# Row-mixed paged sliding-window attention layer with rotary embeddings and adapters

A Trainium2 kernel in raw Bass, and a series of changes to it. Each change is traced through the code, then its result is given.

Five engine queues run side by side and are ordered only by the named semaphores and, on Pool and DVE, by a `Chain` that waits on its own marks. A first phase loads weights and indices, copies the open cache blocks to `d_new`, and then walks 32 tiles two at a time: PE mixes rows and projects, ACT evacuates and squares, DVE normalises and rotates, and Pool builds mixing weights and scatters new key and value rows. A second phase walks 16 groups of 8 sequences: Pool gathers cached and patched blocks and copies masks, PE forms scores and products, ACT takes exponentials, and DVE takes maxima, transposes and adds. Many buffers are paired by parity, and a reuse is held, directly or through other counts or the queue's own order, until the earlier reader is done. SP stores each finished tile once `y` counts it.

## The inputs

The reference program's inputs, by name, type and shape:

~~~text
x: float32 [128, 32, 256]
itok_B_0_7: int32 [128]
itok_B_1_198: int32 [128]
itok_Bx257_0_4111: int32 [128, 257]
itok_B_37_3939: int32 [128]
itok_B_0_6: int32 [128]
L0_cond_weights: float32 [8, 32, 32]
L1_cond_weights: float32 [200, 32, 32]
L2_cond_Wq: float32 [256, 256]
L2_cond_Wk: float32 [128, 256]
L2_cond_Wv: float32 [128, 256]
L2_cond_Wo: float32 [256, 256]
L2_cond_q_norm_scale: float32 [32]
L2_cond_k_norm_scale: float32 [32]
L2_cond_k_blocks: float32 [4112, 4, 16, 32]
L2_cond_v_blocks: float32 [4112, 4, 16, 32]
L3_cond_W: float32 [256, 256]
L3_cond_A: float32 [8, 16, 256]
L3_cond_Bm: float32 [8, 256, 16]
L3_cond_scalings: float32 [8]
~~~

## The kernel

This version passes the check below. Parts that the changes do not touch are left out, as marked.

~~~python
from contextlib import ExitStack
import numpy as np
import concourse.bass as bass
from concourse import mybir
ALU = mybir.AluOpType
ACT = mybir.ActivationFunctionType
F32 = mybir.dt.float32
BF16 = mybir.dt.bfloat16
I32 = mybir.dt.int32
AX_X = mybir.AxisListType.X
P = 128
SEQS = 128
ROWS = 32
FEAT = 256
TILES = 32
PAIRS = TILES // 2
SPT = 4
HEADS, KVH, HD = 8, 4, 32
BLOCK = 16
BLKW = KVH * BLOCK * HD
NBLOCKS = 16 * 257
SLOTS = 257
WINDOW = 128
WB = 11
WS = 12
SPG = 8
GROUPS = SEQS // SPG
GR = SPG * WS
KEYS = WB * BLOCK
HALF = KEYS // 2
ENT = 3 * SEQS
FIRST_ENT = WINDOW // BLOCK
SKIP = 65536
ADAPTERS, RANK = 8, 16
UNITS = 12
UNITS_AT = ((0, 1), (2, 3), (4, 5), (6, 7), (8,), (9,), (10,), (11,))
NEG = -1.0e30
EPS = 1e-6
MAGIC = 12582912.0
TWO_PI = 6.283185307179586
# ... lines 41 to 44 left out
    def __init__(self, engine, sem):
        self.engine, self.sem, self.base, self.n = engine, sem, 0, 0
    def mark(self, instruction):
        instruction.then_inc(self.sem, 1)
        self.n += 1
    def wait(self):
        self.engine.wait_ge(self.sem, self.base + self.n)
    def link(self, instruction):
        self.mark(instruction)
        self.wait()
    def start(self, base):
        self.base, self.n = base, 0
def spread(ap, axis, n):
    ap = ap.unsqueeze(axis)
    shape = list(ap.shape)
    shape[axis] = n
    return ap.broadcast_to(shape)
def drop(ap):
    return ap.rearrange("p o n -> p (o n)")
def wait_from(engine, sem, value):
    if isinstance(value, int) and value <= 0:
        return
    engine.wait_ge(sem, value)
def build(nc, x, subj, cond, table, lens, adapt, w0, w1, wq, wk, wv, wo, qns, kns, kblk, vblk,
          w3, la, lb, lsc, out):
    with ExitStack() as ctx:
        ctx.enter_context(nc.allow_non_contiguous_dma(reason="index columns and adapter factors"))
        def sb(name, shape, dt=F32):
            return ctx.enter_context(nc.sbuf_tensor(name, shape, dt))
        def sem(name):
            return ctx.enter_context(nc.semaphore(name))
        def dram(name, shape, dt=F32):
            return nc.dram_tensor(name, shape, dt).ap()
        d_mix = dram("mix_scratch", [2, SEQS, ROWS * ROWS])
        d_ent = dram("entry_scratch", [SEQS, 3])
        d_win = dram("window_scratch", [2, SEQS, WS], I32)
        d_row = dram("row_scratch", [SEQS, ROWS], I32)
        d_new = dram("new_scratch", [ENT * BLOCK, 2 * KVH * HD])
        xres = sb("xres", [P, TILES, FEAT])
        qtres = sb("qtres", [P, TILES, 256])
# ... lines 85 to 88 left out
        region = r1[:, 0:2 * 4096].rearrange("p (a n) -> p a n", a=2)
        rp = sb("rope", [P, TILES * 4 * HD])
        rope = rp[:].rearrange("p (t w d) -> p t w d", w=4, d=HD)
        ident = sb("ident", [P, P])
        wqkvT = sb("wqkvT", [P, 2, 512])
# ... lines 94 to 98 left out
        bdmask = sb("bdmask", [P, SPT, ROWS])
        maskA = sb("maskA", [96, SEQS, ROWS], BF16)
        maskB = sb("maskB", [96, BLOCK, WB], BF16)
        mask4 = sb("mask4", [96, 2, SPT, P], BF16)
        admask = sb("admask", [P, SEQS])
        rowidx = sb("rowidx", [P, TILES], I32)
        winidx = sb("winidx", [GR, 2, GROUPS], I32)
        rowcol = sb("rowcol", [P, 2], I32)
        wincol = sb("wincol", [GR, 2], I32)
        kT = r1[:, 0:2 * 1536].rearrange("p (u o r) -> p u o r", u=2, r=GR)
        vT = r1[:, 3072:3072 + SPG * KEYS].rearrange("p (b k) -> p b k", b=SPG)
# ... lines 110 to 112 left out
        def tmp(n, dt=F32):
            a = q1[:, used[0]:used[0] + n]
            used[0] += n
            return a if dt == F32 else a.bitcast(dt)
        eqall = tmp(WB * ENT)
        blk_bc = tmp(ENT)
        e_plus = tmp(ENT)
        v_upper = tmp(ENT)
        v_lower = tmp(ENT)
        rel = tmp(SLOTS)
        tabf = tmp(SLOTS)
        junk = tmp(SLOTS)
        tabi = tmp(SLOTS, I32)
        leni = sb("leni", [P, 1], I32)
        remi = sb("remi", [P, 1], I32)
        len_rem = sb("len_rem", [P, 2, SEQS])
        lens_bc = len_rem[:, 0].bitcast(I32)
        rem_bci = len_rem[:, 1].bitcast(I32)
        lent = sb("lent", [P, TILES], I32)
        adapt_bc = sb("adapt_bc", [P, SEQS], I32)
        mixi = sb("mixi", [P, 2], I32)
        sc_bc = sb("sc_bc", [P, ADAPTERS])
        ns_bc = sb("ns_bc", [P, 2, HD])
        idf = sb("idf", [P, 24])
        rem_bc = sb("rem_bc", [P, SEQS])
        len_f = sb("len_f", [P, SEQS])
        start_bc = sb("start_bc", [P, SEQS])
        blkw = sb("blkw", [P, WS])
        entf = sb("entf", [P, WS])
        enti = sb("enti", [P, 3], I32)
        own = sb("own", [P, 3])
        later = sb("later", [P, 2, 3])
        ub, lo = later[:, 0], later[:, 1]
        difs = sb("difs", [P, 3, 2])
        tok = sb("tok", [P, 12, ROWS])
        rows_i = sb("rows_i", [P, ROWS], I32)
        win_i = sb("win_i", [P, 2, WS], I32)
        pidx = sb("pidx", [P, 4], I32)
        pf = sb("pf", [P, 4])
        ad_f = sb("ad_f", [P, SEQS])
        kmt = sb("kmt", [64, ROWS])
        negk = sb("negk", [P, 1])
# ... lines 155 to 158 left out
        pos = sb("pos", [P, TILES])
        nscale = sb("nscale", [P, 2, 2, HD])
        halfpi = sb("halfpi", [P, 1])
        gates = sb("gates", [1, 4])
# ... lines 163 to 168 left out
        wqkv_raw = wraw[:, 0:1024].rearrange("p (o f) -> p o f", o=4)
        wo_raw = wraw[:, 1024:1536].rearrange("p (o f) -> p o f", o=2)
        w3_raw = wraw[:, 1536:2048].rearrange("p (o f) -> p o f", o=2)
        la_raw = wraw[:, 2048:2304]
        lb_raw = wraw[:, 2304:2560].rearrange("p (c n) -> p c n", c=2)
        mix_raw = r1[:, 2048:4096].rearrange("p (l n) -> p l n", l=2)
        wbd = sb("wbd", [P, 2, 2, SPT * ROWS])
        x1s = sb("x1s", [P, 2, FEAT])
        x2s = sb("x2s", [P, 2, FEAT])
        x2T = sb("x2T", [P, 2, 2, P])
        early = sb("early", [P, 4, 2, 384])
        sq, qn, rc, rs = (early[:, k] for k in range(4))
        ss = sb("ss", [P, 2, 12])
        sd = sb("sd", [P, 2, 12])
        ri = sb("ri", [P, 2, 12])
        stage = sb("stage", [P, 2, 512])
        vnew = len_rem[:]
        qbd = rp[:, 0:2048].rearrange("p (a b c q) -> p a b c q", a=2, b=SPT, c=2)
        prob = rp[:, 2048:2048 + 4 * KEYS].rearrange("p (a c k) -> p a c k", a=2, c=2)
        negm = sb("negm", [P, 2, 2])
        sums = sb("sums", [P, 2, SPT, 2])
        rinv = sb("rinv", [P, SPT, 2])
        probT = rp[0:HALF, 3072:4096].rearrange("p (a h c q) -> p a h c q", a=2, h=2, c=2)
        e1 = early[:].rearrange("p a b n -> p (a b n)")
        osb = e1[:, 0:256].rearrange("p (c b d) -> p c b d", c=2, b=SPT)
        oT = e1[:, 256:512].rearrange("p (c n) -> p c n", c=2)
        x3s = e1[:, 512:768]
        x3T = e1[:, 768:1024].rearrange("p (c n) -> p c n", c=2)
        xam = e1[:, 1024:1152]
        ys = e1[:, 1152:1664].rearrange("p (a n) -> p a n", a=2)
        ps = [ctx.enter_context(nc.psum_tensor(f"bank{i}", [P, 512], F32)) for i in range(8)]
# ... lines 200 to 204 left out
        s = {n: sem(n) for n in (
            "ld_mix", "ld_idx", "ld_w", "ld_x", "ld_x_rest", "consts", "maskA", "mix_gather", "mix_store", "mix_load",
            "ent_out", "ent_bc", "win_out", "win_in", "row_out", "row_in", "ent_idx", "angles", "trig",
            "blk_in0", "blk_in1", "blk_re", "blk_st0", "blk_st1", "wt_pe", "wt_ev", "pool_chain", "dve_chain",
            "wbd", "l0", "x1", "l1", "x2", "xcopy", "xt", "xte", "qkv", "square", "sumsq", "root", "norm",
            "swap", "roped", "vcopy", "qt", "qte", "scat0", "scat1", "vrow",
            "raw_v", "raw_k", "patched",
            "scores", "negmax", "expd", "pt", "pte", "pv", "unit", "unite", "qbd", "oev", "oT", "win_idx", "row_idx", "turned", "mask4", "qzero", "masks",
            "wo", "x3", "x3t", "x3te", "xa", "xam", "l3", "y", "out0", "out1")}
        s_scat = [s["scat0"], s["scat1"]]
        s_out = [s["out0"], s["out1"]]
        s_blk_in, s_blk_st = [s["blk_in0"], s["blk_in1"]], [s["blk_st0"], s["blk_st1"]]
        N_IDX, N_W = 11, 17
        X_FIRST = 6
        d_new_blocks = d_new.rearrange("(b s t) n -> s b (t n)", s=3, t=BLOCK)
        d_patched = d_new.rearrange("(e t) n -> e (t n)", t=BLOCK)
        kflat = kblk.rearrange("n g t d -> n (g t d)")
        vflat = vblk.rearrange("n g t d -> n (g t d)")
        def col(v):
            return v.rearrange("(b o) -> b o", o=1)
        def bcast(v, n):
            return v.partition_broadcast(n)
        block = ctx.enter_context(nc.Block())
        @block.sync
        def _(sp):
            sp.dma_start(mixi[:, 0:1], col(subj)).then_inc(s["ld_mix"], 16)
            sp.dma_start(mixi[:, 1:2], col(cond)).then_inc(s["ld_mix"], 16)
            il = s["ld_idx"]
            sp.dma_start(leni[:], col(lens)).then_inc(il, 16)
            sp.dma_start(tabi, table).then_inc(il, 16)
            sp.dma_start(lens_bc, bcast(lens, P)).then_inc(il, 16)
            for b in range(SPT):
                sp.dma_start(lent[32 * b:32 * b + 32, :],
                             lens.rearrange("(t b) -> b t", b=SPT)[b].partition_broadcast(ROWS)).then_inc(il, 16)
            sp.dma_start(adapt_bc[:], bcast(adapt, P)).then_inc(il, 16)
            sp.dma_start(sc_bc[:], bcast(lsc, P)).then_inc(il, 16)
            sp.dma_start(ns_bc[:, 0, :], bcast(qns, P)).then_inc(il, 16)
            sp.dma_start(ns_bc[:, 1, :], bcast(kns, P)).then_inc(il, 16)
            wl = s["ld_w"]
            sp.dma_start(la_raw, la.rearrange("a r f -> (a r) f")).then_inc(wl, 16)
            for o in range(2):
                for h in range(KVH):
                    sp.dma_start(wqkv_raw[HD * h:HD * h + HD, o, :],
                                 wq[HD * (2 * h + o):HD * (2 * h + o) + HD, :]).then_inc(wl, 16)
                sp.dma_start(wo_raw[:, o, :], wo[P * o:P * o + P, :]).then_inc(wl, 16)
                sp.dma_start(w3_raw[:, o, :], w3[P * o:P * o + P, :]).then_inc(wl, 16)
                sp.dma_start(lb_raw[:, o, :].rearrange("p (a r) -> p a r", a=ADAPTERS),
                             lb[:, P * o:P * o + P, :].rearrange("a o r -> o a r")).then_inc(wl, 16)
            sp.dma_start(wqkv_raw[:, 2, :], wk).then_inc(wl, 16)
            sp.dma_start(wqkv_raw[:, 3, :], wv).then_inc(wl, 16)
            x_rows = x.rearrange("(t b) c f -> (b c) t f", b=SPT)
            sp.dma_start(xres[:, 0:X_FIRST, :], x_rows[:, 0:X_FIRST, :]).then_inc(s["ld_x"], 16)
            sp.wait_ge(s["mix_gather"], 32)
            sp.dma_start(d_mix.rearrange("l b n -> b l n"), mix_raw).then_inc(s["mix_store"], 16)
            sp.wait_ge(s["ent_idx"], 1)
            sp.dma_start(d_ent, blkw[:, FIRST_ENT:FIRST_ENT + 3]).then_inc(s["ent_out"], 16)
            sp.wait_ge(s["mix_store"], 16)
# ... lines 262 to 266 left out
            for e in range(3):
                if e == 2:
                    sp.dma_start(xres[:, X_FIRST:TILES, :], x_rows[:, X_FIRST:TILES, :]).then_inc(s["ld_x_rest"], 16)
                sp.wait_ge(s["blk_re"], 2 * e + 2)
                sp.dma_start(d_new_blocks[e], region[:, (e + 1) % 2, :]).then_inc(s_blk_st[(e + 1) % 2], 16)
            sp.wait_ge(s["row_idx"], 1)
            sp.dma_start(d_row, rows_i[:]).then_inc(s["row_out"], 16)
# ... lines 274 to 280 left out
            def store(m, par):
                sp.wait_ge(s["y"], m + 1)
                sp.dma_start(out.rearrange("(t b) c f -> t (b c) f", b=SPT)[bass.ds(m, 1)].rearrange("t p f -> p (t f)"),
                             ys[:, par, :]).then_inc(s_out[par], 16)
            with sp.Fori(0, TILES // 2) as i:
                store(i * 2, 0)
                store(i * 2 + 1, 1)
# ... lines 288 to 290 left out
        def _(pool):
            ch = Chain(pool, s["pool_chain"])
            g = nc.gpsimd
            kw = dict(allow_small_or_imprecise_dtypes=True)
# ... lines 295 to 322 left out
            gates_set.then_inc(s["consts"], 1)
            pool.wait_ge(s["consts"], 1)
            ch.mark(g.iota(negk[64:96, :], pattern=[[0, 1]], base=0, channel_multiplier=-1, **kw))
            ch.link(g.affine_select(out=maskB[64:96], in_=maskB[64:96], compare_op=ALU.not_equal, fill=NEG, base=0,
                                    pattern=[[0, BLOCK], [1, WB]], channel_multiplier=-1))
            g.memset(gates[:], 0.0).then_inc(s["masks"], 1)
            pool.wait_ge(s["ld_mix"], 32)
            for l, w in ((0, w0), (1, w1)):
                g.indirect_dma_start(mix_raw[:, l, :], None, w.rearrange("n c d -> n (c d)"),
                                     bass.IndirectOffsetOnAxis(ap=mixi[:, l:l + 1], axis=0),
                                     bounds_check=w.shape[0] - 1, oob_is_err=False).then_inc(s["mix_gather"], 16)
            pool.wait_ge(s["ent_idx"], 1)
            def entry_gather(e):
                for kv, src in enumerate((kflat, vflat)):
                    g.indirect_dma_start(blk_raw[:, e % 2, kv, :], None, src,
                                         bass.IndirectOffsetOnAxis(ap=enti[:, e:e + 1], axis=0),
                                         bounds_check=NBLOCKS - 1, oob_is_err=False).then_inc(s_blk_in[e % 2], 16)
            entry_gather(0)
            pool.wait_ge(s["wt_pe"], 5)
            entry_gather(1)
            def gate():
                ch.wait()
                ch.mark(g.tensor_tensor(gates[0:1, 0:1], gates[0:1, 1:2], gates[0:1, 2:3], ALU.add))
            def mix_weights(n, j):
                wait_from(pool, s["l1"], n - 1)
                g.tensor_tensor(wbd[:, j].rearrange("p l (b d) -> p l b d", b=SPT),
                                spread(mixw[:, :, bass.ds(n, 1), :].rearrange("p l o d -> p l (o d)"), 2, SPT),
                                spread(bdmask[:], 1, 2), ALU.mult).then_inc(s["wbd"], 1)
            def swap(n, j):
                pool.wait_ge(s["norm"], n + 1)
                wait_from(pool,  s["roped"], n - 1)
                src = qn[:, j, :].rearrange("p (h u d) -> p h u d", u=2, d=16)
                dst = rs[:, j, :].rearrange("p (h u d) -> p h u d", u=2, d=16)
# ... lines 356 to 360 left out
            def scatter(n, j, first):
                if not first:
                    pool.wait_ge(s_scat[j], (n - j) * 8)
                ch.link(g.tensor_copy(rowcol[:, j:j + 1], rowidx[:, bass.ds(n, 1)]))
                pool.wait_ge(s["roped"], n + 1)
                pool.wait_ge(s["vrow"], n + 1)
                gate()
                g.indirect_dma_start(d_new, bass.IndirectOffsetOnAxis(ap=rowcol[:, j:j + 1], axis=0),
                                     stage[:, j, 256:512], None, bounds_check=ENT * BLOCK - 1, oob_is_err=False
                                     ).then_inc(s_scat[j], 16)
            def part2(i, first, weights):
                for j in range(2):
                    swap(i * 2 + j, j)
                if weights:
                    for j in range(2):
                        mix_weights(i * 2 + 6 + j, j)
                if first:
                    pool.wait_ge(s["row_in"], 16)
                    pool.wait_ge(s_blk_st[0], 16)
                    pool.wait_ge(s_blk_st[1], 32)
                for j in range(2):
                    scatter(i * 2 + j, j, first)
            pool.wait_ge(s["blk_re"], 2)
            entry_gather(2)
            pool.wait_ge(s["mix_load"], 32)
            for n in range(4):
                mix_weights(n, n % 2)
            def masks(m, par, first):
                if not first:
                    pool.wait_ge(s["scores"], m * 4 - 4)
                g.tensor_copy(mask4[:, par].rearrange("p b (r t) -> p b r t", r=4),
                              spread(maskA[:, bass.ds(m * SPT, SPT), :], 2, 4)).then_inc(s["mask4"], 1)
            def columns(grp):
                ch.link(g.tensor_copy(wincol[:], winidx[:, :, bass.ds(grp, 1)].rearrange("p k o -> p (k o)")))
                gate()
            def from_cache(grp):
                for kv, src, done in ((1, vflat, s["raw_v"]), (0, kflat, s["raw_k"])):
                    g.indirect_dma_start(blk_raw[0:GR, 0, kv, :], None, src,
                                         bass.IndirectOffsetOnAxis(ap=wincol[:, 0:1], axis=0),
                                         bounds_check=NBLOCKS - 1, oob_is_err=False).then_inc(done, 16)
            def from_patched(grp):
                pool.wait_ge(s["turned"], grp * 2 + 2)
                gate()
                g.indirect_dma_start(turned[0:GR, :], None, d_patched,
                                     bass.IndirectOffsetOnAxis(ap=wincol[:, 1:2], axis=0),
                                     bounds_check=ENT - 1, oob_is_err=False).then_inc(s["patched"], 16)
            def fetch(grp, m=None):
                from_patched(grp)
                if m is not None:
                    masks(m, 0, False)
                pool.wait_ge(s["patched"], grp * 16 + 16)
                gate()
                columns(grp + 1)
                from_cache(grp + 1)
            mix_weights(4, 0)
            mix_weights(5, 1)
            pool.wait_ge(s["maskA"], 2)
            part2(0, True, True)
            pool.wait_ge(s["win_in"], 32)
            pool.wait_ge(s["blk_re"], 6)
            columns(0)
            from_cache(0)
            base = ch.base + ch.n
            with pool.Fori(1, PAIRS - 3) as i:
                ch.start(base + (i - 1) * 4)
                part2(i, False, True)
                assert ch.n == 4
            ch.start(base + 4 * (PAIRS - 4))
            part2(PAIRS - 3, False, False)
            masks(0, 0, True)
            part2(PAIRS - 2, False, False)
            masks(1, 1, True)
            part2(PAIRS - 1, False, False)
            pool.wait_ge(s["roped"], TILES)
            g.memset(rp[:, 0:2048], 0.0).then_inc(s["qzero"], 1)
            for j in range(2):
                pool.wait_ge(s_scat[j], 16 * TILES // 2)
            fetch(0)
            fetch(1)
            base = ch.base + ch.n
            with pool.Fori(0, GROUPS - 3) as grp:
                ch.start(base + grp * 4)
                fetch(grp + 2, grp * 2 + 2)
                masks(grp * 2 + 3, 1, False)
                assert ch.n == 4
            ch.start(base + 4 * (GROUPS - 3))
            from_patched(GROUPS - 1)
            for m in range(TILES - 4, TILES):
                masks(m, m % 2, False)
        @block.scalar
        def _(act):
            a = nc.scalar
            for n, (dst, w) in enumerate(((wqkvT[:, 0, :], 512), (wqkvT[:, 1, :], 512),
                                          (woT.rearrange("p c n -> p (c n)"), 512),
                                          (w3T[:].rearrange("p c n -> p (c n)"), 512), (None, 0))):
                act.wait_ge(s["wt_pe"], n + 1)
                if dst is not None:
                    a.copy(dst, ps[n % 2][:, 0:w]).then_inc(s["wt_ev"], 1)
                else:
# ... lines 460 to 464 left out
            def entry_out(e):
# ... lines 466 to 469 left out
                if e == 2:
                    act.wait_ge(s_blk_st[1], 16)
                for kv in range(2):
                    a.copy(region[:, (e + 1) % 2, :].rearrange("p (t k g d) -> p k t g d", t=BLOCK, k=2, g=KVH)[:, kv],
                           blk_raw[:, e % 2, kv, :].rearrange("p (g t d) -> p t g d", g=KVH, d=HD)).then_inc(s["blk_re"], 1)
            def xT_out(n, j):
                act.wait_ge(s["xt"], n + 1)
                wait_from(act, s["qkv"], n - 1)
                a.copy(x2T[:, j].rearrange("p c n -> p (c n)"), psT[j][:, 0:256]).then_inc(s["xte"], 1)
            def keep_x(n, j):
                act.wait_ge(s["x2"], n + 1)
                a.copy(xres[:, bass.ds(n, 1), :].rearrange("p t f -> p (t f)"), x2s[:, j, :]).then_inc(s["xcopy"], 1)
            def squares(n, j):
                act.wait_ge(s["qkv"], n + 1)
                wait_from(act, s["sumsq"], n - 1)
                a.activation(sq[:, j, :], psQKV[j][:, 0:384], ACT.Square).then_inc(s["square"], 1)
            def values(n, j):
                wait_from(act, s["vrow"], n - 1)
                a.copy(vnew[:, j, :], psQKV[j][:, 384:512]).then_inc(s["vcopy"], 1)
            def value_rows(n, j, i):
                act.wait_ge(s["vcopy"], n + 1)
                wait_from(act, s_scat[j], i * 16)
                a.copy(stage[:, j, 384:512], vnew[:, j, :]).then_inc(s["vrow"], 1)
            def root(n, j):
                act.wait_ge(s["sumsq"], n + 1)
                wait_from(act, s["norm"], n - 1)
                a.activation(sd[:, j, :], ss[:, j, :], ACT.Sqrt, bias=epsb[:], scale=1.0 / HD).then_inc(s["root"], 1)
            def qT_out(n, j):
                act.wait_ge(s["qt"], n + 1)
                a.copy(qtres[:, bass.ds(n, 1), :].rearrange("p o n -> p (o n)"), psQT[j][:, 0:256]).then_inc(s["qte"], 1)
            def part2(i, s1, s2, s3, s4):
                if s3:
                    for j in range(2):
                        value_rows(i * 2 + j, j, i)
                for j in range(2):
                    if s2:
                        squares(i * 2 + 2 + j, j)
                        values(i * 2 + 2 + j, j)
                if s4:
                    for j in range(2):
                        qT_out(i * 2 - 2 + j, j)
                if s1:
                    for j in range(2):
                        xT_out(i * 2 + 4 + j, j)
                if s2:
                    for j in range(2):
                        root(i * 2 + 2 + j, j)
                if s1:
                    for j in range(2):
                        keep_x(i * 2 + 4 + j, j)
# ... lines 520 to 545 left out
            def exps(n, b, m, first_tiles):
                act.wait_ge(s["negmax"], n + 1)
                if not (isinstance(n, int) and n < 2):
                    act.wait_ge(s["pt"], n - 1)
                if b % 4 == 0 and not first_tiles:
                    act.wait_ge(s["oev"], m - 1)
                for c in range(2):
# ... lines 553 to 556 left out
            def x3T_out(m):
                act.wait_ge(s["x3t"], m + 1)
                wait_from(act, s["l3"], m)
                a.copy(x3T.rearrange("p c n -> p (c n)"), psZ[:, 256:512]).then_inc(s["x3te"], 1)
            def group(grp, first, last):
                npar = (grp + 1) % 2
                for b in range(SPG):
                    n = grp * SPG + b
                    if not (last and b == SPG - 1):
                        m = grp * 2 + (b + 1) // 4
                        exps(n + 1, (b + 1) % SPG, m, first and b + 1 < SPG)
                    if b % 4 == 3 and not (first and b < 4):
                        x3T_out(grp * 2 + (b // 4 - 1))
                    if not last:
                        for u in UNITS_AT[b]:
                            unit_out(grp + 1, npar, u)
            for u in range(UNITS):
                if u == 0:
                    act.wait_ge(s_blk_st[0], 16)
                    act.wait_ge(s_blk_st[1], 32)
                unit_out(0, 0, u)
            exps(0, 0, 0, True)
            group(0, True, False)
            with act.Fori(1, GROUPS - 1) as grp:
                group(grp, False, False)
            group(GROUPS - 1, False, True)
            x3T_out(TILES - 1)
        @block.vector
        def _(dve):
            v = nc.vector
            ch = Chain(dve, s["dve_chain"])
            link = ch.link
            dve.wait_ge(s["consts"], 1)
            dve.wait_ge(s["ld_idx"], 16 * N_IDX)
            ch.mark(v.tensor_scalar(remi[:], leni[:], 15, None, ALU.bitwise_and))
            ch.mark(v.tensor_scalar(rem_bci, lens_bc, 15, None, ALU.bitwise_and))
            ch.mark(v.tensor_scalar(pidx[:, 1:2], pidx[:, 0:1], 31, None, ALU.bitwise_and))
            ch.mark(v.tensor_scalar(pidx[:, 2:3], pidx[:, 0:1], 4, None, ALU.logical_shift_right))
            ch.mark(v.tensor_copy(idf[:, 3:4], leni[:]))
            ch.mark(v.tensor_copy(tabf, tabi))
            ch.mark(v.tensor_copy(len_f[:], lens_bc))
            ch.mark(v.tensor_copy(pos[:], lent[:]))
            ch.mark(v.tensor_copy(ad_f[:], adapt_bc[:]))
            ch.wait()
            ch.mark(v.tensor_copy(idf[:, 0:1], remi[:]))
            ch.mark(v.tensor_copy(rem_bc[:], rem_bci))
            ch.mark(v.tensor_copy(pf[:, 1:3], pidx[:, 1:3]))
            ch.wait()
            ch.mark(v.memset(win_i[:], SKIP))
            link(v.tensor_tensor(idf[:, 1:2], idf[:, 3:4], idf[:, 0:1], ALU.subtract))
            link(v.tensor_scalar(idf[:, 2:3], idf[:, 1:2], 1.0 / BLOCK, -float(FIRST_ENT), ALU.mult, ALU.add))
            link(v.tensor_scalar(rel, rel, idf[:, 2:3], None, ALU.subtract))
            for i in range(WB):
                ch.mark(v.scalar_tensor_tensor(out=eqall[:, i * ENT:i * ENT + SLOTS], in0=rel, scalar=float(i), in1=tabf,
                                               op0=ALU.is_equal, op1=ALU.mult, accum_out=blkw[:, i:i + 1]))
            ch.wait()
            v.tensor_copy(enti[:], blkw[:, FIRST_ENT:FIRST_ENT + 3]).then_inc(s["ent_idx"], 1)
            link(v.tensor_scalar(pos[:], pos[:], pf[:, 1:2], None, ALU.add))
            link(v.tensor_tensor(ang, spread(pos[:], 2, 16), spread(invf[:], 1, TILES), ALU.mult))
            link(v.tensor_scalar(kq, ang, 1.0 / TWO_PI, MAGIC, ALU.mult, ALU.add))
            link(v.tensor_scalar(kq, kq, MAGIC, None, ALU.subtract))
            for c in (PI2_HI, PI2_MID, PI2_LO):
                link(v.scalar_tensor_tensor(out=ang, in0=kq, scalar=-c, in1=ang, op0=ALU.mult, op1=ALU.add))
            link(v.tensor_scalar(ang, ang, 3.1415925, -3.1415925, ALU.min, ALU.max))
            v.scalar_tensor_tensor(out=kq, in0=ang, scalar=-1.0, in1=ang, op0=ALU.mult, op1=ALU.max).then_inc(s["angles"], 1)
            ch.mark(v.tensor_scalar(nscale[:, 0, 0, :], ns_bc[:, 0, :], 1.0, float(FEAT) ** -0.5, ALU.add, ALU.mult))
            ch.mark(v.tensor_scalar(nscale[:, 1, 0, :], ns_bc[:, 1, :], 1.0, None, ALU.add))
            ch.wait()
            ch.mark(v.tensor_copy(nscale[:, :, 1, 16:32], nscale[:, :, 0, 0:16]))
            ch.mark(v.tensor_scalar(nscale[:, :, 1, 0:16], nscale[:, :, 0, 16:32], -1.0, None, ALU.mult))
            ch.wait()
            dve.wait_ge(s["trig"], 1)
# ... lines 629 to 638 left out
            def turn(grp, kv):
                dve.wait_ge(s["raw_v" if kv else "raw_k"], grp * 16 + 16)
                if not (isinstance(grp, int) and grp < 1):
                    dve.wait_ge(s["unit"], grp * UNITS - (8 if kv else 4))
                v.tensor_copy(turned[0:GR, :].rearrange("p (t k g d) -> p k t g d", t=BLOCK, k=2, g=KVH)[:, kv],
                              blk_raw[0:GR, 0, kv, :].rearrange("p (g t d) -> p t g d", g=KVH, d=HD)).then_inc(s["turned"], 1)
            def add1(n, j):
                dve.wait_ge(s["l0"], n + 1)
                wait_from(dve, s["l1"], n - 1)
                v.tensor_tensor(x1s[:, j, :], xres[:, bass.ds(n, 1), :].rearrange("p o f -> p (o f)"),
                                psMix[j][:, 0:256], ALU.add).then_inc(s["x1"], 1)
            def add2(n, j):
                dve.wait_ge(s["l1"], n + 1)
                wait_from(dve, s["xt"], n - 1)
                wait_from(dve, s["xcopy"], n - 1)
                v.tensor_tensor(x2s[:, j, :], x1s[:, j, :], psMix[j][:, 0:256], ALU.add).then_inc(s["x2"], 1)
            def sumsq(n, j):
                dve.wait_ge(s["square"], n + 1)
                wait_from(dve, s["root"], n - 1)
                v.tensor_reduce(ss[:, j, :], sq[:, j, :].rearrange("p (h d) -> p h d", d=HD), axis=AX_X,
                                op=ALU.add).then_inc(s["sumsq"], 1)
            def norm(n, j):
                dve.wait_ge(s["root"], n + 1)
                ch.link(v.reciprocal(ri[:, j, :], sd[:, j, :]))
                wait_from(dve, s["swap"], n - 1)
                v.tensor_tensor(qn[:, j, :].rearrange("p (h d) -> p h d", d=HD),
                                psQKV[j][:, 0:384].rearrange("p (h d) -> p h d", d=HD),
                                spread(ri[:, j, :], 2, HD), ALU.mult
                                ).then_inc(s["norm"], 1)
            def rotate(n, j):
                dve.wait_ge(s["norm"], n + 1)
                for a_, b_, w in ((0, 8, 0), (8, 12, 2)):
                    ch.mark(v.tensor_tensor(rc[:, j, 32 * a_:32 * b_].rearrange("p (h d) -> p h d", d=HD),
                                            qn[:, j, 32 * a_:32 * b_].rearrange("p (h d) -> p h d", d=HD),
                                            spread(drop(rope[:, bass.ds(n, 1), w, :]), 1, b_ - a_), ALU.mult))
            def finish(n, j, i):
                ch.wait()
                dve.wait_ge(s["swap"], n + 1)
                wait_from(dve, s["qt"], n - 1)
                wait_from(dve, s_scat[j], i * 16)
                v.tensor_tensor(stage[:, j, 0:384], rc[:, j, :], rs[:, j, :], ALU.add).then_inc(s["roped"], 1)
            def part2(i, s1, s2, s3):
                if s1:
                    for j in range(2):
                        add1(i * 2 + 4 + j, j)
                if s3:
                    for j in range(2):
                        rotate(i * 2 + j, j)
                if s1:
                    for j in range(2):
                        add2(i * 2 + 4 + j, j)
                if s2:
                    for j in range(2):
                        sumsq(i * 2 + 2 + j, j)
                if s3:
                    for j in range(2):
                        finish(i * 2 + j, j, i)
                if s2:
                    for j in range(2):
                        norm(i * 2 + 2 + j, j)
            dve.wait_ge(s["ld_x"], 16)
            for j in range(2):
                add1(0 + j, j)
            dve.wait_ge(s["masks"], 1)
            link(v.tensor_tensor(start_bc[:], len_f[:], rem_bc[:], ALU.subtract))
            link(v.tensor_scalar(start_bc[:], start_bc[:], 1.0 / BLOCK, -float(FIRST_ENT), ALU.mult, ALU.add))
            v.tensor_tensor(maskA[0:64], spread(rem_bc[0:64, :], 2, ROWS),
                            spread(kmt[:], 1, SEQS), ALU.is_equal).then_inc(s["maskA"], 1)
            v.tensor_scalar(maskA[64:96], spread(start_bc[64:96, :], 2, ROWS),
                            negk[64:96, :], None, ALU.is_lt).then_inc(s["maskA"], 1)
            for j in range(2):
                add2(0 + j, j)
# ... lines 711 to 737 left out
            T = lambda k: tok[:, k, :]
# ... lines 739 to 791 left out
            def maxes(n, b):
                dve.wait_ge(s["scores"], n + 1)
                v.tensor_reduce(negm[:, b % 2, :], psS[b % 2][:, 0:2 * KEYS].rearrange("p (c k) -> p c k", c=2),
                                axis=AX_X, op=ALU.max, negate=True).then_inc(s["negmax"], 1)
            def probT_out(n, b):
                dve.wait_ge(s["pt"], n + 1)
                if not (isinstance(n, int) and n < 2):
                    dve.wait_ge(s["pv"], n - 1)
                v.tensor_copy(probT[:, b % 2].rearrange("p a c q -> p (a c q)"), psP[b % 2][0:HALF, :]).then_inc(s["pte"], 1)
# ... lines 801 to 811 left out
            def heads_T(m):
                dve.wait_ge(s["oev"], m + 1)
                ch.wait()
                wait_from(dve, s["wo"], m)
                v.transpose(oT.rearrange("p c n -> p (c n)"), osb.rearrange("p c b d -> p (c b d)")).then_inc(s["oT"], 1)
            def add3(m):
                dve.wait_ge(s["wo"], m + 1)
                v.tensor_tensor(x3s, xres[:, bass.ds(m, 1), :].rearrange("p o f -> p (o f)"), psZ[:, 0:256],
                                ALU.add).then_inc(s["x3"], 1)
            def adapt_in(m):
                dve.wait_ge(s["xa"], m + 1)
                v.tensor_tensor(xam.rearrange("p (b t) -> p b t", b=SPT), psZ[:, 0:P].rearrange("p (b t) -> p b t", b=SPT),
                                spread(admask[:, bass.ds(m * SPT, SPT)], 2, ROWS),
                                ALU.mult).then_inc(s["xam"], 1)
            def add4(m, par):
                dve.wait_ge(s["l3"], m + 1)
                if isinstance(m, int) and m < 2:
                    pass
                else:
                    dve.wait_ge(s_out[par], (m - par) * 8)
                v.tensor_tensor(ys[:, par, :], x3s, psZ[:, 256:512], ALU.add).then_inc(s["y"], 1)
# ... lines 833 to 878 left out
        def _(pe):
            t_ = nc.tensor
            pe.wait_ge(s["consts"], 1)
            pe.wait_ge(s["ld_w"], 16 * N_W)
            packs = [[wqkv_raw[:, o, 0:P] for o in range(4)],
                     [wqkv_raw[:, o, P:2 * P] for o in range(4)],
# ... lines 885 to 894 left out
            def mix0(n, j):
                pe.wait_ge(s["wbd"], n + 1)
                wait_from(pe, s["x2"], n - 1)
                t_.matmul(psMix[j][:, 0:256], wbd[:, j, 0, :],
                          xres[:, bass.ds(n, 1), :].rearrange("p o f -> p (o f)"), start=True, stop=True).then_inc(s["l0"], 1)
            def mix1(n, j):
                pe.wait_ge(s["x1"], n + 1)
                t_.matmul(psMix[j][:, 0:256], wbd[:, j, 1, :], x1s[:, j, :], start=True, stop=True
                          ).then_inc(s["l1"], 1)
            def xT(n, j):
                pe.wait_ge(s["x2"], n + 1)
                wait_from(pe, s["xte"], n - 1)
                for c in range(2):
                    ins = t_.transpose(psT[j][:, P * c:P * c + P], x2s[:, j, P * c:P * c + P], ident[:])
                ins.then_inc(s["xt"], 1)
            def qkv(n, j):
                pe.wait_ge(s["xte"], n + 1)
                wait_from(pe, s["norm"], n - 1)
                wait_from(pe, s["vcopy"], n - 1)
                for c in range(2):
                    ins = t_.matmul(psQKV[j][:, :], x2T[:, j, c, :], wqkvT[:, c, :], start=(c == 0), stop=(c == 1))
                ins.then_inc(s["qkv"], 1)
            def qT(n, j):
                pe.wait_ge(s["roped"], n + 1)
                wait_from(pe, s["qte"], n - 1)
                for u in range(2):
                    ins = t_.transpose(psQT[j][:, P * u:P * u + P], stage[:, j, P * u:P * u + P], ident[:])
                ins.then_inc(s["qt"], 1)
            def part2(i, s1, s2, s4):
                if s1:
                    for j in range(2):
                        mix0(i * 2 + 4 + j, j)
                if s2:
                    qkv(i * 2 + 2, 0)
                if s4:
                    for j in range(2):
                        qT(i * 2 - 2 + j, j)
                if s1:
                    for j in range(2):
                        mix1(i * 2 + 4 + j, j)
                if s2:
                    qkv(i * 2 + 3, 1)
                if s1:
                    for j in range(2):
                        xT(i * 2 + 4 + j, j)
            pe.wait_ge(s["ld_x"], 16)
            part2(-2, True, False, False)
            part2(-1, True, True, False)
            part2(0, True, True, False)
            pe.wait_ge(s["ld_x_rest"], 16)
            part2(1, True, True, True)
            with pe.Fori(2, PAIRS - 2) as i:
                part2(i, True, True, True)
            part2(PAIRS - 2, False, True, True)
            part2(PAIRS - 1, False, False, True)
            part2(PAIRS, False, False, True)
            pe.wait_ge(s["qte"], TILES)
            pe.wait_ge(s["norm"], TILES)
            def unit(grp, u, first):
                if not (first and u < 2):
                    pe.wait_ge(s["unite"], grp * UNITS + (u - 1))
                if u == 0:
                    pe.wait_ge(s["patched"], grp * 16 + 16)
                if u < 8:
# ... lines 959 to 972 left out
            def scores(n, b, par, grp, m):
                if not (isinstance(n, int) and n < 2):
                    pe.wait_ge(s["expd"], n - 1)
                if b % 4 == 0:
# ... lines 977 to 988 left out
            def probs_T(n, b):
                pe.wait_ge(s["expd"], n + 1)
                if not (isinstance(n, int) and n < 2):
                    pe.wait_ge(s["pte"], n - 1)
                for h in range(2):
# ... lines 994 to 1009 left out
            def project(m):
                pe.wait_ge(s["oT"], m + 1)
                wait_from(pe, s["y"], m)
                for c in range(2):
                    ins = t_.matmul(psZ[:, 0:256], oT[:, c, :], woT[:, c, :], start=(c == 0), stop=(c == 1))
                ins.then_inc(s["wo"], 1)
            def x3_T(m):
                pe.wait_ge(s["x3"], m + 1)
                wait_from(pe, s["y"], m)
                for c in range(2):
                    ins = t_.transpose(psZ[:, 256 + P * c:256 + P * c + P], x3s[:, P * c:P * c + P], ident[:])
                ins.then_inc(s["x3t"], 1)
            def adapter(m):
                pe.wait_ge(s["x3te"], m + 1)
                for c in range(2):
                    ins = t_.matmul(psZ[:, 0:P], laT[:, c, :], x3T[:, c, :], start=(c == 0), stop=(c == 1))
                ins.then_inc(s["xa"], 1)
            def last(m):
                pe.wait_ge(s["xam"], m + 1)
                for c in range(2):
                    t_.matmul(psZ[:, 256:512], x3T[:, c, :], w3T[:, c, :], start=(c == 0), stop=False)
                t_.matmul(psZ[:, 256:512], xam, lbT[:], start=False, stop=True).then_inc(s["l3"], 1)
# ... lines 1032 to 1063 left out
_INS = ("x", "itok_B_0_7", "itok_B_1_198", "itok_Bx257_0_4111", "itok_B_37_3939", "itok_B_0_6",
# ... lines 1065 to 1067 left out
def kernel(**inputs):
# ... lines 1069 to 1074 left out
    for name in _INS:
        a = _np.ascontiguousarray(inputs[name])
        arrays[f"in_{name}"] = a
        args.append(nc.dram_tensor(f"in_{name}", a.shape, _mybir.dt.from_np(a.dtype), kind="ExternalInput").ap())
    out = nc.dram_tensor("out", (SEQS, ROWS, FEAT), _mybir.dt.float32, kind="ExternalOutput").ap()
# ... lines 1080 to 1083 left out
~~~

## The check

Each version is built for the chip and then run in the instruction-level simulator with its race detector on. The run must end, and the outputs must be finite and agree with the reference within bounds. A version can fail by a data race (a PSUM bank conflict among them), a semaphore race, a deadlock, NaN or inf, wrong values, a read of memory that it has not written, or a refusal by the build. The simulator fills memory that was never written with NaN and refuses most reads of bytes that still belong to an earlier tile.

## Change 1, to the kernel above

~~~diff
--- before.py
+++ after.py
@@ -404,17 +404,15 @@
                 g.indirect_dma_start(turned[0:GR, :], None, d_patched,
                                      bass.IndirectOffsetOnAxis(ap=wincol[:, 1:2], axis=0),
                                      bounds_check=ENT - 1, oob_is_err=False).then_inc(s["patched"], 16)
-            def fetch(grp, m=None):
+            def fetch(grp):
                 from_patched(grp)
-                if m is not None:
-                    masks(m, 0, False)
                 pool.wait_ge(s["patched"], grp * 16 + 16)
                 gate()
                 columns(grp + 1)
                 from_cache(grp + 1)
             mix_weights(4, 0)
             mix_weights(5, 1)
-            pool.wait_ge(s["maskA"], 2)
+            pool.wait_ge(s["maskA"], 1)
             part2(0, True, True)
             pool.wait_ge(s["win_in"], 32)
             pool.wait_ge(s["blk_re"], 6)
@@ -440,7 +438,8 @@
             base = ch.base + ch.n
             with pool.Fori(0, GROUPS - 3) as grp:
                 ch.start(base + grp * 4)
-                fetch(grp + 2, grp * 2 + 2)
+                fetch(grp + 2)
+                masks(grp * 2 + 2, 0, False)
                 masks(grp * 2 + 3, 1, False)
                 assert ch.n == 4
             ch.start(base + 4 * (GROUPS - 3))
@@ -589,7 +588,7 @@
             dve.wait_ge(s["consts"], 1)
             dve.wait_ge(s["ld_idx"], 16 * N_IDX)
             ch.mark(v.tensor_scalar(remi[:], leni[:], 15, None, ALU.bitwise_and))
-            ch.mark(v.tensor_scalar(rem_bci, lens_bc, 15, None, ALU.bitwise_and))
+            ch.mark(v.tensor_scalar(rem_bci[:], lens_bc[:], 15, None, ALU.bitwise_and))
             ch.mark(v.tensor_scalar(pidx[:, 1:2], pidx[:, 0:1], 31, None, ALU.bitwise_and))
             ch.mark(v.tensor_scalar(pidx[:, 2:3], pidx[:, 0:1], 4, None, ALU.logical_shift_right))
             ch.mark(v.tensor_copy(idf[:, 3:4], leni[:]))
~~~

The `masks` call for even tiles moves from inside `fetch` to after it, Pool's wait on `maskA` drops from 2 to 1, and two operands gain `[:]`. Two things are to be checked: whether both DVE writes of `maskA` are ordered before the first `masks` read, and whether every wait in `fetch(grp + 2)` can be met before `masks(grp * 2 + 2, 0, False)` is issued.

DVE issues its writes of `maskA[0:64]` and `maskA[64:96]` directly ahead of `add2(0 + j, j)`. Pool's `mix_weights(5, 1)`, just before the lowered wait, waits for `l1` ≥ 4, so for `mix1(3, 1)`. That needs `x1` ≥ 4 from `add1(3, 1)`, which needs `l0` ≥ 4 from `mix0(3, 1)`, which needs `x2` ≥ 2, both early `add2` calls. The second mask write starts at partition 64 and `x2s` at partition 0; the Trainium skill's VectorE page holds such an instruction until every earlier Vector instruction has finished. Both writes are complete before Pool passes `mix_weights(5, 1)`, and `masks(0, 0, True)` comes later.

`fetch(grp + 2)` opens with `from_patched`, whose wait on `turned` already stood ahead of the copy. New ahead of it are the `patched` wait, `gate()`, `columns(grp + 3)` and `from_cache(grp + 3)`. `patched` reaches `(grp + 2) * 16 + 16` through the gather just issued. `gate()` and `columns` wait on Pool's own chain, four marks per trip as asserted, and `from_cache` waits for nothing. None of them needs the moved mask copy.

Verdict: it passes the check.

Result: the version passed the check.

## Change 2, to the kernel above

~~~diff
--- before.py
+++ after.py
@@ -214,7 +214,7 @@
         s_scat = [s["scat0"], s["scat1"]]
         s_out = [s["out0"], s["out1"]]
         s_blk_in, s_blk_st = [s["blk_in0"], s["blk_in1"]], [s["blk_st0"], s["blk_st1"]]
-        N_IDX, N_W = 11, 17
+        N_IDX, N_W = 11, 19
         X_FIRST = 6
         d_new_blocks = d_new.rearrange("(b s t) n -> s b (t n)", s=3, t=BLOCK)
         d_patched = d_new.rearrange("(e t) n -> e (t n)", t=BLOCK)
@@ -246,7 +246,9 @@
                 for h in range(KVH):
                     sp.dma_start(wqkv_raw[HD * h:HD * h + HD, o, :],
                                  wq[HD * (2 * h + o):HD * (2 * h + o) + HD, :]).then_inc(wl, 16)
-                sp.dma_start(wo_raw[:, o, :], wo[P * o:P * o + P, :]).then_inc(wl, 16)
+                for u in range(2):
+                    sp.dma_start(wo_raw[:, o, P * u:P * u + P].rearrange("p (g d) -> p g d", d=HD),
+                                 wo[P * o:P * o + P, :].rearrange("o (g u d) -> u o g d", u=2, d=HD)[u]).then_inc(wl, 16)
                 sp.dma_start(w3_raw[:, o, :], w3[P * o:P * o + P, :]).then_inc(wl, 16)
                 sp.dma_start(lb_raw[:, o, :].rearrange("p (a r) -> p a r", a=ADAPTERS),
                              lb[:, P * o:P * o + P, :].rearrange("a o r -> o a r")).then_inc(wl, 16)
~~~

Each `wo` row block is now loaded into `wo_raw` by two DMAs that regroup its columns by `u`, and `N_W` becomes 19. Two things are to be checked: whether the increments queued on `ld_w` total exactly 16 * `N_W`, and whether the column order in `wo_raw`, as `packs` reads it, gives each `woT[:, c, :]` the head order of `oT[:, c, :]`.

`ld_w` is raised by one `la_raw` load, by eight loads for each `o` (four of `wq`, two of `wo`, one each of `w3` and `lb`), and by `wk` and `wv`: 1 + 16 + 2 = 19. `pe.wait_ge(s["ld_w"], 16 * N_W)` asks for 304, the full sum, so PE starts with every load landed.

`project` contracts each partition of `oT[:, c, :]` with the same partition of `woT[:, c, :]`, so both must name the same head and dimension. In the kernel above, 32-column block k of `wo_raw` is head k, and from that order `packs` delivers the `woT` that `oT` needs. The diff leaves `packs`, `oT` and `project` alone.

Now block 4u + g holds head 2g + u: blocks 0 to 7 hold heads 0, 2, 4, 6, 1, 3, 5, 7. Blocks 0 and 7 keep their heads. The other six hand `project` another head's weights, so six of eight head contributions in `psZ[:, 0:256]` are wrong and pass through `x3s` into the output.

Verdict: it gives wrong values.

Result: the version gave wrong values.

~~~text
output 0 (128, 32, 256): relative error 1.817e-01 (under 2e-2 is asked for); farthest at (12, 22, 189): -0.40383148193359375 for -4.209138870239258
~~~

## Change 3, on top of change 1

~~~diff
--- before.py
+++ after.py
@@ -412,7 +412,7 @@
                 from_cache(grp + 1)
             mix_weights(4, 0)
             mix_weights(5, 1)
-            pool.wait_ge(s["maskA"], 1)
+            pool.wait_ge(s["maskA"], 2)
             part2(0, True, True)
             pool.wait_ge(s["win_in"], 32)
             pool.wait_ge(s["blk_re"], 6)
@@ -588,17 +588,17 @@
             dve.wait_ge(s["consts"], 1)
             dve.wait_ge(s["ld_idx"], 16 * N_IDX)
             ch.mark(v.tensor_scalar(remi[:], leni[:], 15, None, ALU.bitwise_and))
-            ch.mark(v.tensor_scalar(rem_bci[:], lens_bc[:], 15, None, ALU.bitwise_and))
+            ch.mark(v.tensor_scalar(rem_bci, lens_bc, 15, None, ALU.bitwise_and))
             ch.mark(v.tensor_scalar(pidx[:, 1:2], pidx[:, 0:1], 31, None, ALU.bitwise_and))
             ch.mark(v.tensor_scalar(pidx[:, 2:3], pidx[:, 0:1], 4, None, ALU.logical_shift_right))
             ch.mark(v.tensor_copy(idf[:, 3:4], leni[:]))
             ch.mark(v.tensor_copy(tabf, tabi))
-            ch.mark(v.tensor_copy(len_f[:], lens_bc))
+            ch.mark(v.tensor_copy(len_f[:], lens_bc[:]))
             ch.mark(v.tensor_copy(pos[:], lent[:]))
             ch.mark(v.tensor_copy(ad_f[:], adapt_bc[:]))
             ch.wait()
             ch.mark(v.tensor_copy(idf[:, 0:1], remi[:]))
-            ch.mark(v.tensor_copy(rem_bc[:], rem_bci))
+            ch.mark(v.tensor_copy(rem_bc[:], rem_bci[:]))
             ch.mark(v.tensor_copy(pf[:, 1:3], pidx[:, 1:3]))
             ch.wait()
             ch.mark(v.memset(win_i[:], SKIP))
~~~

Pool's wait on `maskA` returns to 2, and `[:]` is removed from one DVE instruction's operands and added to the source operands of two copies. Two things are to be checked: whether both `maskA` increments can occur without needing Pool work placed after that wait, and whether `lens_bc[:]` and `rem_bci[:]` denote the same bytes, shape and dtype as the bare views.

Pool arrives at this wait through `mix_weights(5, 1)`, which waits for `l1` ≥ 4. That is `mix1(3, 1)`, which needs `x1` ≥ 4 from `add1(3, 1)`, then `l0` ≥ 4 from `mix0(3, 1)`, then `x2` ≥ 2. Both `add2` calls that raise `x2` are queued behind the two `maskA` writes on DVE. Those writes need `masks` ≥ 1, raised by `g.memset(gates[:], 0.0)`, and the two `add1` calls before them need `wbd` ≥ 2 from the first `mix_weights` calls; all of that Pool work is placed earlier. The count is 2 when Pool asks for 2.

`lens_bc` and `rem_bci` are `len_rem[:, 0].bitcast(I32)` and `len_rem[:, 1].bitcast(I32)`: [128, 128] int32 views, 512 bytes per partition each. `[:]` takes all of dim 0 and leaves dim 1 whole, so start, steps, counts and dtype stay equal and `tensor_copy` still converts int32 to float32. `rem_bci` is read after the `ch.wait()` that covers its write among nine marks. The instructions are unchanged.

Verdict: it passes the check.

Result: the version passed the check.

## Change 4, on top of change 1

~~~diff
--- before.py
+++ after.py
@@ -232,7 +232,7 @@
             il = s["ld_idx"]
             sp.dma_start(leni[:], col(lens)).then_inc(il, 16)
             sp.dma_start(tabi, table).then_inc(il, 16)
-            sp.dma_start(lens_bc, bcast(lens, P)).then_inc(il, 16)
+            sp.dma_start(lens_bc[:], bcast(lens, P)).then_inc(il, 16)
             for b in range(SPT):
                 sp.dma_start(lent[32 * b:32 * b + 32, :],
                              lens.rearrange("(t b) -> b t", b=SPT)[b].partition_broadcast(ROWS)).then_inc(il, 16)
@@ -376,8 +376,8 @@
                         mix_weights(i * 2 + 6 + j, j)
                 if first:
                     pool.wait_ge(s["row_in"], 16)
-                    pool.wait_ge(s_blk_st[0], 16)
-                    pool.wait_ge(s_blk_st[1], 32)
+                    pool.wait_ge(s_blk_st[0], 32)
+                    pool.wait_ge(s_blk_st[1], 16)
                 for j in range(2):
                     scatter(i * 2 + j, j, first)
             pool.wait_ge(s["blk_re"], 2)
@@ -412,7 +412,7 @@
                 from_cache(grp + 1)
             mix_weights(4, 0)
             mix_weights(5, 1)
-            pool.wait_ge(s["maskA"], 1)
+            pool.wait_ge(s["maskA"], 2)
             part2(0, True, True)
             pool.wait_ge(s["win_in"], 32)
             pool.wait_ge(s["blk_re"], 6)
@@ -588,7 +588,7 @@
             dve.wait_ge(s["consts"], 1)
             dve.wait_ge(s["ld_idx"], 16 * N_IDX)
             ch.mark(v.tensor_scalar(remi[:], leni[:], 15, None, ALU.bitwise_and))
-            ch.mark(v.tensor_scalar(rem_bci[:], lens_bc[:], 15, None, ALU.bitwise_and))
+            ch.mark(v.tensor_scalar(rem_bci, lens_bc, 15, None, ALU.bitwise_and))
             ch.mark(v.tensor_scalar(pidx[:, 1:2], pidx[:, 0:1], 31, None, ALU.bitwise_and))
             ch.mark(v.tensor_scalar(pidx[:, 2:3], pidx[:, 0:1], 4, None, ALU.logical_shift_right))
             ch.mark(v.tensor_copy(idf[:, 3:4], leni[:]))
~~~

Pool's thresholds on `s_blk_st[0]` and `s_blk_st[1]` before the first `scatter` become 32 and 16, its `maskA` wait returns to 2, and `[:]` is added or dropped on some operands. Two things are to be checked: whether the `d_new_blocks` stores raise each `s_blk_st` semaphore to its new threshold, and whether both `maskA` increments can occur without Pool work placed after that wait.

SP's `for e in range(3)` signals `s_blk_st[(e + 1) % 2]`: index 1, then 0, then 1, 16 each time. `s_blk_st[0]` ends at 16 and `s_blk_st[1]` at 32, the counts that ACT's `act.wait_ge(s_blk_st[0], 16)` and `act.wait_ge(s_blk_st[1], 32)` use. Pool, in `part2(0, True, True)`, asks 32 of the first and parks ahead of `scatter(0, 0, True)`.

With no scatter, `scat0` stays 0, and ACT's `value_rows(2, 0, 1)` waits for 16. `squares(4, 0)` is behind it, so `square` stays 4 and DVE's `sumsq(4, 0)` waits for 5. Pool has issued `mix_weights` for 0 to 7, so `wbd` stays 8 and PE's `mix0(8, 0)` waits for 9. `y` stays 0 and SP's first `store` waits for 1. No queue can raise `s_blk_st[0]`.

The `maskA` wait is sound: `mix_weights(5, 1)` before it needs `l1` ≥ 4, hence `add1(3, 1)`, queued on DVE behind both `maskA` writes. The kernel deadlocks on `s_blk_st[0]`.

Verdict: it deadlocks.

Result: the version deadlocked.

~~~text
DeadlockException: Deadlock detected!
simulate(): machine quiescent with 6 timeline(s) still parked — deadlock:
  The program has branches, so an instruction said to be still to come may never run.
  Core 0: PL is stuck at I-246 (EventSemaphore, just before kernel.py:364): blk_st0 (Sem122) is 16 and must be >= 32. Everything found on this core that adds to it has run; SP I-95 (DMACopy, kernel.py:271) is the last in program order.
  Core 0: PE is stuck at I-2198 (RegisterAlu, just before kernel.py:897): wbd (Sem128) is 8 and must be >= 9. PL I-357 (TensorTensor, kernel.py:348) would add 1, but comes 45 instructions after I-246, where PL is stuck; 1 more instruction would add to it.
[cut]
~~~
